# # Rework of the start-up: merged conditioning load, PE warm-up matmuls, first weight load on the Activation queue, and tile 1's split activations moved off GpSimd

A Trainium2 kernel in raw Bass, reviewed for correctness before it was run.

## The reference

~~~python
import numpy as np
import jax
import jax.numpy as jnp
def _softmax(x, axis=-1):
    return jax.nn.softmax(x, axis=axis)
def _gelu(x):
    return jax.nn.gelu(x, approximate=True)
def _silu(x):
    return jax.nn.silu(x)
def _sigmoid(x):
    return jax.nn.sigmoid(x)
def _layernorm(x, axis=-1, eps=1e-05):
    m = jnp.mean(x, axis=axis, keepdims=True)
    v = jnp.var(x, axis=axis, keepdims=True)
    return (x - m) / jnp.sqrt(v + eps)
def _scatter_add(tgt, idx, src, axis=0):
    return tgt.at[idx].add(src)
def _segment_sum(src, seg, n):
    return jax.ops.segment_sum(src, seg, n)
kernel_name = 'mk_cond_seq_d1_seqx_r4_389f8b'
def setup_inputs(seed: int=0):
    np.random.seed(seed)
    _w = jnp.asarray
    def _rec_inputs():
        import jax
        import jax.numpy as jnp
        _rk = jax.random.key(seed)
        x = -0.0003929 + 0.9999 * jax.random.normal(jax.random.fold_in(_rk, 1), (32, 256, 256), jnp.float32)
        _lenS = 256 - jax.random.randint(jax.random.fold_in(_rk, 7), (32,), 0, max(1, 256 // 4) + 1, jnp.int32)
        _lenS2 = 256 - jax.random.randint(jax.random.fold_in(_rk, 8), (32,), 0, max(1, 256 // 4) + 1, jnp.int32)
        cond_256 = -0.0209273 + 1.04763 * jax.random.normal(jax.random.fold_in(_rk, 11), (32, 64), jnp.float32)
        return (x, cond_256)
    x, cond_256 = _rec_inputs()
    def _L0_cond_setup():
        import jax, jax.numpy as jnp
        import numpy as np
        EPS = 1e-06
        def act_quant(x):
            scale = 127.0 / jnp.clip(jnp.max(jnp.abs(x), axis=-1, keepdims=True), 1e-05, None)
            return jnp.clip(jnp.round(x * scale), -128.0, 127.0) / scale
        def weight_quant(w):
            scale = 1.0 / jnp.clip(jnp.mean(jnp.abs(w)), 1e-05, None)
            return jnp.clip(jnp.round(w * scale), -1.0, 1.0) / scale
        key = jax.random.key(seed)
        k0, k1, k2, k3, k4 = jax.random.split(key, 5)
        B, S, D, FF, C = (4, 1024, 256, 1024, 64)
        return {'x': jax.random.normal(k0, (B, S, D), jnp.float32), 'cond': jax.random.normal(k1, (B, C), jnp.float32), 'norm_w': jax.random.normal(k2, (D, C), jnp.float32) * 0.02, 'up_w': jax.random.normal(k3, (2 * FF, D), jnp.float32) * 0.02, 'down_w': jax.random.normal(k4, (D, FF), jnp.float32) * 0.02}
    _L0_cond_all = _L0_cond_setup()
    _L0_cond_in = {k: v for k, v in _L0_cond_all.items() if k in ('norm_w', 'up_w', 'down_w')}
    del _L0_cond_all
    return {'x': x, 'cond_256': cond_256, 'L0_cond_norm_w': _L0_cond_in['norm_w'], 'L0_cond_up_w': _L0_cond_in['up_w'], 'L0_cond_down_w': _L0_cond_in['down_w']}
def reference(x, cond_256, L0_cond_norm_w, L0_cond_up_w, L0_cond_down_w):
    import jax
    import jax.numpy as jnp
    def _L0_cond_ref(x, cond, norm_w, up_w, down_w):
        import jax, jax.numpy as jnp
        import numpy as np
        EPS = 1e-06
        def act_quant(x):
            scale = 127.0 / jnp.clip(jnp.max(jnp.abs(x), axis=-1, keepdims=True), 1e-05, None)
            return jnp.clip(jnp.round(x * scale), -128.0, 127.0) / scale
        def weight_quant(w):
            scale = 1.0 / jnp.clip(jnp.mean(jnp.abs(w)), 1e-05, None)
            return jnp.clip(jnp.round(w * scale), -1.0, 1.0) / scale
        scale = cond @ norm_w.T + 1.0
        ms = jnp.mean(x * x, axis=-1, keepdims=True)
        h = x * (scale[:, None, :] * jax.lax.rsqrt(ms + EPS))
        u = h @ up_w.T
        val, gate = jnp.split(u, 2, axis=-1)
        h = val * jax.nn.gelu(gate, approximate=False)
        hq = h + jax.lax.stop_gradient(act_quant(h) - h)
        wq = down_w + jax.lax.stop_gradient(weight_quant(down_w) - down_w)
        y = hq @ wq.T
        return y + x
    x = _L0_cond_ref(x, cond_256, L0_cond_norm_w, L0_cond_up_w, L0_cond_down_w)
    return x
_drawn_inputs = setup_inputs
def setup_inputs(seed=0):
    import zlib
    import numpy as np
    out = dict(_drawn_inputs(seed))
    spreads = {}
    factors = {'cond_256': 8.0, 'L0_cond_norm_w': 8.0}
    for name, (base, spread) in spreads.items():
        noise = np.random.default_rng([zlib.crc32(name.encode()), seed]).standard_normal(out[name].shape)
        drawn = base * np.exp(spread * noise) if base else spread * noise
        out[name] = jnp.asarray(drawn.astype(out[name].dtype))
    for name, factor in factors.items():
        out[name] = (out[name] * factor).astype(out[name].dtype)
    return out
~~~

## The kernel before

This version passed the check below.

~~~python
from contextlib import ExitStack
import concourse.bass as bass
from concourse import mybir
P = 128
def build(nc, x, x_t, cond_t, norm_w_t, up_w_t, down_w_t, out):
    fp32, fp32r, bf16, i16 = mybir.dt.float32, mybir.dt.float32r, mybir.dt.bfloat16, mybir.dt.int16
    ALU, ACT, AX = mybir.AluOpType, mybir.ActivationFunctionType, mybir.AxisListType
    B, _, _, D = x.shape
    D = x.shape[3]
    TPB = x.shape[2]
    C = cond_t.shape[0]
    KD = D // P
    NP = up_w_t.shape[0]
    W = up_w_t.shape[4]
    FF = NP * W
    KF = FF // P
    TILES = B * TPB
    UNIT = 4
    UNITS = TILES // UNIT
    RMS_EPS = 1e-6
    CLIP = 1e-5
    ROUND = 1.5 * 2.0 ** 23
    LAG = 3
    ctx = ExitStack()
    with ctx:
        def sb(name, shape, dt):
            return ctx.enter_context(nc.sbuf_tensor(name, shape, dt))
        def ps(name, shape, dt):
            return ctx.enter_context(nc.psum_tensor(name, shape, dt))
        def sem(name):
            return ctx.enter_context(nc.semaphore(name))
        up_raw = sb("up_raw", [P, NP * 2, KD, W], fp32)
        up_hi = sb("up_hi", [P, NP * 2, KD, W], fp32r)
        up_lo = sb("up_lo", [P, NP * 2, KD, W], fp32r)
        down_raw = sb("down_raw", [P, KF, D], fp32)
        down_tmp = sb("down_tmp", [P, KF, D], fp32)
        down_t = sb("down_t", [P, KF, D], bf16)
        cond_sb = sb("cond_sb", [C, B], fp32)
        norm_sb = sb("norm_sb", [C, D], fp32)
        scale_t = sb("scale_t", [P, KD, B], fp32)
        ones = sb("ones", [P, P], fp32)
        ident = sb("ident", [P, P], bf16)
        minus_half = sb("minus_half", [P, 1], fp32)
        rms_eps = sb("rms_eps", [P, 1], fp32)
        abs_sum = sb("abs_sum", [P, 1], fp32)
        mean_abs = sb("mean_abs", [P, 1], fp32)
        down_scale = sb("down_scale", [P, 1], fp32)
        x_all = sb("x_all", [P, B, TPB, D], fp32)
        xt_in = [sb(f"xt_in{i}", [P, KD, TPB, P], fp32) for i in range(2)]
        scaled = [sb(f"scaled{i}", [P, KD, P], fp32) for i in range(2)]
        a_hi = [sb(f"a_hi{i}", [P, KD, P], fp32r) for i in range(2)]
        a_lo = [sb(f"a_lo{i}", [P, KD, P], fp32r) for i in range(2)]
        squares = [sb(f"squares{i}", [P, D], fp32) for i in range(2)]
        mean_sq = sb("mean_sq", [P, UNIT], fp32)
        mean_sq_eps = sb("mean_sq_eps", [P, UNIT], fp32)
        rstd = sb("rstd", [P, UNIT], fp32)
        gelu = [sb(f"gelu{i}", [P, W], fp32) for i in range(NP)]
        h = [sb(f"h{i}", [P, FF], fp32) for i in range(2)]
        h_max = sb("h_max", [P, UNIT], fp32)
        last_max = sb("last_max", [P, 3], fp32)
        q_step = sb("q_step", [P, UNIT], fp32)
        q_scale = sb("q_scale", [P, UNIT], fp32)
        y_scale = sb("y_scale", [P, 2 * UNIT], fp32)
        q_rounded = [sb(f"q_rounded{i}", [P, FF], fp32) for i in range(2)]
        q = [sb(f"q{i}", [P, FF], bf16) for i in range(2)]
        q_t = [sb(f"q_t{i}", [P, KF, P], bf16) for i in range(2 * UNIT)]
        y_sb = [sb(f"y_sb{i}", [P, TPB, D], fp32) for i in range(4)]
        p_gate = [ps(f"p_gate{i}", [P, W], fp32) for i in range(NP)]
        p_val = [ps(f"p_val{i}", [P, W], fp32) for i in range(NP)]
        p_y = [ps(f"p_y{i}", [P, 512], fp32) for i in range(4)]
        TAIL = TILES - UNIT - LAG
        p_tail = [p_y[1], p_y[0], p_y[2], p_y[3], p_gate[0], p_val[0], p_y[1]]
        p_last = [p_gate[1][:, :].bitcast(bf16), p_val[1][:, :].bitcast(bf16)]
        HALF = FF // 2
        LAST_AT = TILES - 3
        def y_bank(u, j):
            static = isinstance(u, int) and UNIT * u + j >= TAIL
            return p_tail[UNIT * u + j - TAIL] if static else p_y[j % 2]
        up_in = [sem(f"up_in{i}") for i in range(NP * 2 * KD)]
        down_in = sem("down_in")
        cond_in = sem("cond_in")
        norm_in = sem("norm_in")
        xt_landed = [sem(f"xt_landed{i}") for i in range(2)]
        x_landed = [sem(f"x_landed{i}") for i in range(2)]
        stored = [sem(f"stored{i}") for i in range(4)]
        consts_ready = sem("consts_ready")
        ident_ready = sem("ident_ready")
        pool_step = sem("pool_step")
        dve_step = sem("dve_step")
        last_step = sem("last_step")
        last_rounded = sem("last_rounded")
        last_q = [sem(f"last_q{i}") for i in range(2)]
        last_qt = [sem(f"last_qt{i}") for i in range(2)]
        last_qt_ready = [sem(f"last_qt_ready{i}") for i in range(2)]
        scale_done = sem("scale_done")
        scale_ready = sem("scale_ready")
        up_hi_ready = sem("up_hi_ready")
        up_lo_ready = sem("up_lo_ready")
        abs_ready = sem("abs_ready")
        total_done = sem("total_done")
        ternary_step = sem("ternary_step")
        down_ready = sem("down_ready")
        y_scale_ready = sem("y_scale_ready")
        first_a_ready = sem("first_a_ready")
        a_ready = sem("a_ready")
        a_hi_ready = sem("a_hi_ready")
        squares_done = sem("squares_done")
        rstd_ready = sem("rstd_ready")
        gate_done = sem("gate_done")
        val_done = sem("val_done")
        gelu_done = sem("gelu_done")
        h_done = sem("h_done")
        q_rounded_ready = sem("q_rounded_ready")
        q_ready = sem("q_ready")
        qt_landed = [sem(f"qt_landed{i}") for i in range(2 * UNIT)]
        y_done = sem("y_done")
        y_ready = sem("y_ready")
        def slot(u, j):
            return (j + UNIT, 1) if isinstance(u, int) and u == UNITS - 1 else (j, u + 1)
        def y_slot(u, i):
            return i + 2 if isinstance(u, int) and u == UNITS - 1 else i
        def units(eng, body, last=None):
            body(0, True)
            with eng.Fori(1, UNITS) as u:
                body(u, False)
        block = ctx.enter_context(nc.Block())
        @block.sync
        def _(sp):
            def load_xt(u, i):
                sp.dma_start(xt_in[i][:, :, :, :], x_t[bass.ds(2 * u + i, 1)]).then_inc(xt_landed[i], 16)
            def load_x(u, i):
                b = 2 * u + i
                sp.dma_start(x_all[:, bass.ds(b, 1), :, :],
                             x[bass.ds(b, 1)].rearrange("b p j d -> p b j d")).then_inc(x_landed[i], 16)
            def store(u, i):
                b = 2 * u + i
                n = y_slot(u, i)
                sp.wait_ge(y_ready, UNIT * u + TPB * i + TPB)
                sp.dma_start(out[bass.ds(b, 1)].rearrange("b p j d -> p b j d"),
                             y_sb[n][:, :, :].rearrange("p (b j) d -> p b j d", b=1)).then_inc(stored[n], 16)
            tiles = sp.alloc_register("tiles")
            def transpose(u, j):
                count = UNIT * u + j + 1
                if not isinstance(u, int):
                    sp.reg_mov(tiles, count)
                    count = tiles
                sp.wait_ge(q_ready, 1)
                sp.wait_ge(q_ready, count)
                n, _ = slot(u, j)
                sp.dma_start_transpose(q_t[n][:, :, :], q[j % 2][:, :]).then_inc(qt_landed[n], 16)
            def load_up(c):
                for k in range(KD):
                    sp.dma_start(up_raw[:, c, k, :], up_w_t[c // 2, c % 2, :, k, :]).then_inc(up_in[c * KD + k], 16)
            sp.dma_start(cond_sb[:, :], cond_t).then_inc(cond_in, 16)
            sp.dma_start(norm_sb[:, :], norm_w_t).then_inc(norm_in, 16)
            load_xt(0, 0)
            load_up(0)
            load_up(1)
            load_up(2)
            load_x(0, 0)
            load_up(3)
            sp.dma_start(down_raw[:, :, :], down_w_t).then_inc(down_in, 16)
            load_xt(0, 1)
            load_x(0, 1)
            def unit(u, first, last):
                for j in range(UNIT):
                    i = j // TPB
                    if j >= 1:
                        transpose(u, j - 1)
                    elif not first:
                        transpose(u - 1, UNIT - 1)
                    if j % TPB == 0 and not first and not last:
                        store(u - 1, i)
                    if j % TPB == TPB - 1 and not last:
                        if first:
                            sp.wait_ge(first_a_ready, 1)
                        sp.wait_ge(a_ready, UNIT * u + j)
                        sp.wait_ge(squares_done, UNIT * u + j)
                        load_xt(u + 1, i)
                        load_x(u + 1, i)
            unit(0, True, False)
            with sp.Fori(1, UNITS - 1) as u:
                unit(u, False, False)
            unit(UNITS - 1, False, True)
            for u in (UNITS - 2, UNITS - 1):
                for i in range(2):
                    store(u, i)
            for i in range(2):
                sp.wait_ge(stored[i], 16 * UNITS)
                sp.wait_ge(stored[i + 2], 16)
        @block.gpsimd
        def _(pool):
            pool.memset(ones[:, :], 1.0).then_inc(consts_ready, 1)
            pool.memset(minus_half[:, :], -0.5).then_inc(pool_step, 1)
            pool.memset(rms_eps[:, :], RMS_EPS).then_inc(pool_step, 1)
            pool.memset(ident[:, :], 0.0).then_inc(pool_step, 1)
            pool.wait_ge(pool_step, 3)
            pool.affine_select(out=ident[:, :], in_=ident[:, :], compare_op=ALU.not_equal, fill=1.0, base=0,
                               pattern=[[-1, P]], channel_multiplier=1).then_inc(ident_ready, 1)
            pool.wait_ge(scale_ready, 1)
            BEFORE, PER_TILE = 3, 3
            def tile(u, j, first):
                i, half, s = j // TPB, j % TPB, j % 2
                t = UNIT * u + j
                step = BEFORE + 1 + PER_TILE * (t - 1)
                b = 2 * u + i
                if half == 0:
                    pool.wait_ge(xt_landed[i], 16 * (u + 1))
                if not (first and j < 2):
                    pool.wait_ge(val_done, NP * (t - 1))
                scale = scale_t[:, :, bass.ds(b, 1)].to_broadcast([P, KD, P])
                def mean():
                    pool.wait_ge(squares_done, t + 1)
                    pool.tensor_tensor(mean_sq_eps[:, j:j + 1], mean_sq[:, j:j + 1], rms_eps[:, :],
                                       ALU.add).then_inc(pool_step, 1)
                def product():
                    pool.tensor_tensor(scaled[s][:, :, :], xt_in[i][:, :, half, :], scale,
                                       ALU.mult).then_inc(pool_step, 1)
                    pool.tensor_tensor(a_hi[s][:, :, :], xt_in[i][:, :, half, :], scale,
                                       ALU.mult).then_inc(pool_step, 1)
                def low_part():
                    pool.tensor_tensor(a_lo[s][:, :, :], scaled[s][:, :, :], a_hi[s][:, :, :].bitcast(fp32),
                                       ALU.subtract).then_inc(a_ready, 1)
                if first and j == 0:
                    mean()
                    pool.wait_ge(pool_step, BEFORE + 1)
                elif first:
                    product()
                    pool.wait_ge(pool_step, step + 2)
                    low_part()
                    mean()
                    pool.wait_ge(pool_step, step + 3)
                else:
                    mean()
                    product()
                    pool.wait_ge(pool_step, step + 3)
                    low_part()
                pool.tensor_tensor(rstd[:, j:j + 1], mean_sq_eps[:, j:j + 1], minus_half[:, :],
                                   ALU.pow).then_inc(rstd_ready, 1)
            def unit(u, first):
                for j in range(UNIT):
                    tile(u, j, first)
            units(pool, unit)
        @block.scalar
        def _(act):
            def square(u, j, first=False):
                if not (first and j < 2):
                    act.wait_ge(squares_done, UNIT * u + j - 1)
                i = j // TPB
                if j % TPB == 0:
                    act.wait_ge(x_landed[i], 16 * (u + 1))
                b = 2 * u + i
                act.activation(squares[j % 2][:, :], x_all[:, bass.ds(b, 1), j % TPB, :].rearrange("p b d -> p (b d)"), ACT.Square,
                               scale=D ** -0.5, accum_out=mean_sq[:, j:j + 1]).then_inc(squares_done, 1)
            def integers(u, j, first):
                t = UNIT * u + j
                act.wait_ge(q_rounded_ready, t + 1)
                if not (first and j < 2):
                    before = (u, j - 2) if j >= 2 else (u - 1, j - 2 + UNIT)
                    n, count = slot(*before)
                    act.wait_ge(qt_landed[n], 16 * count)
                act.activation(q[j % 2][:, :], q_rounded[j % 2][:, :], ACT.Copy, bias=-ROUND).then_inc(q_ready, 1)
            act.preload_act_table(ACT.Gelu)
            for c in range(NP * 2):
                for k in range(KD):
                    act.wait_ge(up_in[c * KD + k], 16)
                    act.activation(up_hi[:, c, k, :], up_raw[:, c, k, :], ACT.Copy).then_inc(up_hi_ready, 1)
                if c == 2:
                    square(0, 0, True)
            square(0, 1, True)
            def unit(u, first, last=False):
                for j in range(UNIT):
                    t = UNIT * u + j
                    act.wait_ge(rstd_ready, t + 1)
                    for c in range(NP):
                        act.wait_ge(gate_done, NP * t + c + 1)
                        if not (first and j == 0):
                            act.wait_ge(h_done, NP * (t - 1) + c + 1)
                        act.activation(gelu[c][:, :], p_gate[c][:, :], ACT.Gelu,
                                       scale=rstd[:, j:j + 1]).then_inc(gelu_done, 1)
                        if c == 0 and j >= 1:
                            integers(u, j - 1, first)
                        elif c == 0 and not first:
                            integers(u - 1, UNIT - 1, False)
                    if first and j == 0:
                        act.wait_ge(down_in, 16)
                        act.activation(down_tmp[:, :, :], down_raw[:, :, :], ACT.Abs,
                                       accum_out=abs_sum[:, :]).then_inc(abs_ready, 1)
                    if j + 2 < UNIT:
                        square(u, j + 2)
                    elif not last:
                        square(u + 1, j + 2 - UNIT)
            unit(0, True)
            with act.Fori(1, UNITS - 1) as u:
                unit(u, False)
            unit(UNITS - 1, False, last=True)
            act.wait_ge(last_rounded, 1)
            n, count = slot(UNITS - 1, UNIT - 3)
            act.wait_ge(qt_landed[n], 16 * count)
            act.activation(q[1][:, 0:HALF], q_rounded[1][:, 0:HALF], ACT.Copy, bias=-ROUND).then_inc(last_q[0], 1)
            act.wait_ge(last_qt[0], 1)
            act.activation(q_t[-1][:, 0:KF // 2, :], p_last[0][:, 0:HALF].rearrange("p (k t) -> p k t", t=P),
                           ACT.Copy).then_inc(last_qt_ready[0], 1)
        @block.vector
        def _(dve):
            for i in range(2):
                dve.sem_inc(stored[i], 16)
            dve.wait_ge(scale_done, 1)
            nc.vector.tensor_scalar(scale_t[:, :, :], p_y[0][:, 0:KD * B].rearrange("p (k b) -> p k b", k=KD),
                                    1.0, None, ALU.add).then_inc(scale_ready, 1)
            dve.wait_ge(xt_landed[0], 16)
            dve.wait_ge(scale_ready, 1)
            for k in range(KD):
                last = nc.vector.tensor_scalar(a_hi[0][:, k, :], xt_in[0][:, k, 0, :], scale_t[:, k, 0:1], None,
                                               ALU.mult)
            last.then_inc(a_hi_ready, 1)
            dve.wait_ge(a_hi_ready, 1)
            for k in range(KD):
                last = nc.vector.scalar_tensor_tensor(a_lo[0][:, k, :], xt_in[0][:, k, 0, :], scale_t[:, k, 0:1],
                                                      a_hi[0][:, k, :].bitcast(fp32),
                                                      op0=ALU.mult, op1=ALU.subtract)
            last.then_inc(first_a_ready, 1)
            for c in range(NP * 2 * KD):
                dve.wait_ge(up_hi_ready, c + 1)
                cols = (slice(None), c // KD, c % KD, slice(None))
                nc.vector.tensor_tensor(up_lo[cols], up_raw[cols], up_hi[cols].bitcast(fp32),
                                        ALU.subtract).then_inc(up_lo_ready, 1)
            def ternary(stage):
                if stage == 0:
                    dve.wait_ge(total_done, 1)
                    nc.vector.tensor_scalar(mean_abs[:, :], p_y[1][:, 0:1], 1.0 / (FF * D), CLIP,
                                            ALU.mult, ALU.max).then_inc(ternary_step, 1)
                    dve.wait_ge(ternary_step, 1)
                    nc.vector.reciprocal(down_scale[:, :], mean_abs[:, :]).then_inc(ternary_step, 1)
                    dve.wait_ge(ternary_step, 2)
                    nc.vector.tensor_scalar(down_tmp[:, :, :], down_raw[:, :, :], down_scale[:, 0:1], ROUND,
                                            ALU.mult, ALU.add).then_inc(ternary_step, 1)
                if stage == 1:
                    dve.wait_ge(ternary_step, 3)
                    nc.vector.tensor_scalar(down_tmp[:, :, :], down_tmp[:, :, :], ROUND, 1.0,
                                            ALU.subtract, ALU.min).then_inc(ternary_step, 1)
                if stage == 2:
                    dve.wait_ge(ternary_step, 4)
                    nc.vector.tensor_scalar(down_t[:, :, :], down_tmp[:, :, :], -1.0, None,
                                            ALU.max).then_inc(down_ready, 1)
            PER_TILE = 3
            def finish(u, j):
                i, half = j // TPB, j % TPB
                t = UNIT * u + j
                dve.wait_ge(y_done, t + 1)
                dve.wait_ge(y_scale_ready, t + 1)
                n, m = y_slot(u, i), slot(u, j)[0]
                if half == 0 and n == i:
                    dve.wait_ge(stored[i], 16 * (u + 1))
                nc.vector.scalar_tensor_tensor(y_sb[n][:, half, :], y_bank(u, j)[:, 0:D], y_scale[:, m:m + 1],
                                               x_all[:, bass.ds(2 * u + i, 1), half, :].rearrange("p b d -> p (b d)"),
                                               op0=ALU.mult, op1=ALU.add).then_inc(y_ready, 1)
            def last_quantised(t, s):
                j = t % UNIT
                dve.wait_ge(h_done, NP * (t + 1))
                nc.vector.tensor_reduce(last_max[:, 2:3], h[s][:, HALF:FF], axis=AX.X, op=ALU.max,
                                        apply_absolute_value=True).then_inc(last_step, 1)
                dve.wait_ge(last_step, 3)
                nc.vector.tensor_scalar(q_step[:, j:j + 1], last_max[:, 2:3], last_max[:, 1:2], 1.0 / 127.0,
                                        ALU.max, ALU.mult).then_inc(last_step, 1)
                dve.wait_ge(last_step, 4)
                nc.vector.reciprocal(q_scale[:, j:j + 1], q_step[:, j:j + 1]).then_inc(last_step, 1)
                dve.wait_ge(q_ready, t - 1)
                dve.wait_ge(last_step, 5)
                for half, done in ((0, last_rounded), (1, last_step)):
                    cols = slice(half * HALF, (half + 1) * HALF)
                    nc.vector.tensor_scalar(q_rounded[s][:, cols], h[s][:, cols], q_scale[:, j:j + 1], ROUND,
                                            ALU.mult, ALU.add).then_inc(done, 1)
                m = slot(t // UNIT, j)[0]
                nc.vector.tensor_scalar(y_scale[:, m:m + 1], q_step[:, j:j + 1], mean_abs[:, 0:1], None,
                                        ALU.mult).then_inc(y_scale_ready, 1)
                n, count = slot(t // UNIT, j - 2)
                dve.wait_ge(qt_landed[n], 16 * count)
                dve.wait_ge(last_step, 6)
                nc.vector.tensor_scalar(q[s][:, HALF:FF], q_rounded[s][:, HALF:FF], ROUND, None,
                                        ALU.subtract).then_inc(last_q[1], 1)
            def unit(u, first, last=False):
                for j in range(UNIT):
                    t, s = UNIT * u + j, j % 2
                    step = PER_TILE * t
                    dve.wait_ge(rstd_ready, t + 1)
                    for c in range(NP):
                        dve.wait_ge(val_done, NP * t + c + 1)
                        dve.wait_ge(gelu_done, NP * t + c + 1)
                        nc.vector.scalar_tensor_tensor(h[s][:, c * W:(c + 1) * W], p_val[c][:, :],
                                                       rstd[:, j:j + 1], gelu[c][:, :],
                                                       op0=ALU.mult, op1=ALU.mult).then_inc(h_done, 1)
                        if first and j == 1 and c == 0:
                            ternary(1)
                        if last and j == UNIT - 1 and c == 0:
                            dve.wait_ge(h_done, NP * t + 1)
                            nc.vector.tensor_reduce(last_max[:, 0:1], h[s][:, 0:HALF], axis=AX.X, op=ALU.max,
                                                    apply_absolute_value=True).then_inc(last_step, 1)
                            dve.wait_ge(last_step, 1)
                            nc.vector.tensor_scalar(last_max[:, 1:2], last_max[:, 0:1], CLIP, None,
                                                    ALU.max).then_inc(last_step, 1)
                        if c == 0 and not last:
                            if j >= LAG:
                                finish(u, j - LAG)
                            elif not first:
                                finish(u - 1, j - LAG + UNIT)
                    if last and j == UNIT - 1:
                        last_quantised(t, s)
                        break
                    dve.wait_ge(h_done, NP * (t + 1))
                    nc.vector.tensor_reduce(h_max[:, j:j + 1], h[s][:, :], axis=AX.X, op=ALU.max,
                                            apply_absolute_value=True).then_inc(dve_step, 1)
                    dve.wait_ge(dve_step, step + 1)
                    nc.vector.tensor_scalar(q_step[:, j:j + 1], h_max[:, j:j + 1], CLIP, 1.0 / 127.0,
                                            ALU.max, ALU.mult).then_inc(dve_step, 1)
                    dve.wait_ge(dve_step, step + 2)
                    nc.vector.reciprocal(q_scale[:, j:j + 1], q_step[:, j:j + 1]).then_inc(dve_step, 1)
                    if not (first and j < 2):
                        dve.wait_ge(q_ready, t - 1)
                    dve.wait_ge(dve_step, step + 3)
                    nc.vector.tensor_scalar(q_rounded[s][:, :], h[s][:, :], q_scale[:, j:j + 1], ROUND,
                                            ALU.mult, ALU.add).then_inc(q_rounded_ready, 1)
                    if first and j == 0:
                        ternary(0)
                    if first and j == 1:
                        ternary(2)
                    m = slot(u, j)[0]
                    nc.vector.tensor_scalar(y_scale[:, m:m + 1], q_step[:, j:j + 1], mean_abs[:, 0:1], None,
                                            ALU.mult).then_inc(y_scale_ready, 1)
            unit(0, True)
            with dve.Fori(1, UNITS - 1) as u:
                unit(u, False)
            unit(UNITS - 1, False, last=True)
            for t in range(TAIL, TILES):
                finish(t // UNIT, t % UNIT)
                if t == TAIL:
                    dve.wait_ge(last_qt[1], 1)
                    nc.vector.tensor_copy(q_t[-1][:, KF // 2:KF, :],
                                          p_last[1][:, 0:HALF].rearrange("p (k t) -> p k t", t=P)
                                          ).then_inc(last_qt_ready[1], 1)
        @block.tensor
        def _(pe):
            pe.wait_ge(cond_in, 16)
            pe.wait_ge(norm_in, 16)
            for k in range(KD):
                last = nc.tensor.matmul(p_y[0][:, k * B:(k + 1) * B], norm_sb[:, k * P:(k + 1) * P], cond_sb[:, :],
                                        start=True, stop=True)
            last.then_inc(scale_done, 1)
            def up(u, j, c, first):
                s = j % 2
                t = UNIT * u + j
                if c == 0:
                    if first and j == 0:
                        pe.wait_ge(first_a_ready, 1)
                    else:
                        pe.wait_ge(a_ready, t)
                for which, bank, done, read in ((0, p_gate[c], gate_done, gelu_done), (1, p_val[c], val_done, h_done)):
                    col = 2 * c + which
                    if not (first and j == 0):
                        pe.wait_ge(read, NP * (t - 1) + c + 1)
                    products = [(a_lo[s], up_hi, up_hi_ready), (a_hi[s], up_lo, up_lo_ready), (a_hi[s], up_hi, None)]
                    for n, (a, w, part) in enumerate(products):
                        for k in range(KD):
                            if first and j == 0 and part is not None:
                                pe.wait_ge(part, col * KD + k + 1)
                            last = nc.tensor.matmul(bank[:, :], a[:, k, :], w[:, col, k, :],
                                                    start=(n == 0 and k == 0),
                                                    stop=(n == len(products) - 1 and k == KD - 1))
                    last.then_inc(done, 1)
            def down(u, j, first):
                t = UNIT * u + j
                n, count = slot(u, j)
                by_halves = n == len(q_t) - 1
                if not by_halves:
                    pe.wait_ge(qt_landed[n], 16 * count)
                bank = y_bank(u, j)
                if bank in p_gate:
                    pe.wait_ge(gelu_done, NP * (TILES - 1) + p_gate.index(bank) + 1)
                elif bank in p_val:
                    pe.wait_ge(h_done, NP * (TILES - 1) + p_val.index(bank) + 1)
                elif by_halves:
                    pe.wait_ge(y_ready, TAIL + 1)
                elif bank in p_y[:2] and not (first and j < 2):
                    pe.wait_ge(y_ready, t - 1)
                if first and j == 0:
                    pe.wait_ge(down_ready, 1)
                for k in range(KF):
                    if by_halves and k % (KF // 2) == 0:
                        pe.wait_ge(last_qt_ready[k // (KF // 2)], 1)
                    last = nc.tensor.matmul(bank[:, 0:D], q_t[n][:, k, :], down_t[:, k, :],
                                            start=(k == 0), stop=(k == KF - 1))
                last.then_inc(y_done, 1)
            def unit(u, first, last=False):
                for j in range(UNIT):
                    up(u, j, 0, first)
                    if last:
                        pass
                    elif j >= LAG:
                        down(u, j - LAG, first)
                    elif not first:
                        down(u - 1, j - LAG + UNIT, False)
                    if first and j == 1:
                        pe.wait_ge(consts_ready, 1)
                        pe.wait_ge(abs_ready, 1)
                        nc.tensor.matmul(p_y[1][:, 0:1], ones[:, :], abs_sum[:, :], start=True,
                                         stop=True).then_inc(total_done, 1)
                    up(u, j, 1, first)
            unit(0, True)
            with pe.Fori(1, UNITS - 1) as u:
                unit(u, False)
            unit(UNITS - 1, False, last=True)
            for t in range(TAIL, TILES):
                if t == LAST_AT:
                    pe.wait_ge(ident_ready, 1)
                    for half in range(2):
                        pe.wait_ge(last_q[half], 1)
                        for k in range(KF // 2):
                            col = half * HALF + k * P
                            last = nc.tensor.transpose(p_last[half][:, k * P:(k + 1) * P], q[1][:, col:col + P],
                                                       ident[:, :])
                        last.then_inc(last_qt[half], 1)
                down(t // UNIT, t % UNIT, False)
def kernel(x, cond_256, L0_cond_norm_w, L0_cond_up_w, L0_cond_down_w):
    import numpy as np
    import concourse.bacc as bacc
    from concourse.bass_utils import run_bass_kernel_spmd
    B, S, D = x.shape
    KD, TPB = D // P, S // P
    FF = L0_cond_down_w.shape[1]
    W = 512
    tokens = np.ascontiguousarray(x).reshape(B, P, TPB, D)
    laid = {
        "x": tokens,
        "x_t": np.ascontiguousarray(tokens.reshape(B, P, TPB, KD, P).transpose(0, 4, 3, 2, 1)),
        "cond_t": np.ascontiguousarray(np.asarray(cond_256).T),
        "norm_w_t": np.ascontiguousarray(np.asarray(L0_cond_norm_w).T),
        "up_w_t": np.ascontiguousarray(
            np.asarray(L0_cond_up_w).reshape(2, FF // W, W, KD, P)[::-1].transpose(1, 0, 4, 3, 2)),
        "down_w_t": np.ascontiguousarray(np.asarray(L0_cond_down_w).reshape(D, FF // P, P).transpose(2, 1, 0)),
    }
    nc = bacc.Bacc("TRN2", target_bir_lowering=False, num_devices=1)
    args = [nc.dram_tensor(name, a.shape, mybir.dt.from_np(a.dtype), kind="ExternalInput").ap()
            for name, a in laid.items()]
    out = nc.dram_tensor("out", (B, P, TPB, D), mybir.dt.float32, kind="ExternalOutput").ap()
    build(nc, *args, out)
    r = run_bass_kernel_spmd(nc, [laid], core_ids=[0])
    return r.results[0]["out"].reshape(B, S, D)
~~~

## The change

The change shortens the time before the first up-projection. It merges the condition and norm weights into one DMA, issues the first up-weight block from the Activation queue, and keeps TensorE busy with dummy matmuls while data arrives. The high and low fp32r parts of tiles 0 and 1 come from VectorE and ScalarE, and GpSimd starts producing them at tile 2. For those two tiles the matmuls are reordered so that products needing only `up_hi` run first and the `up_lo` products close each group.

~~~diff
--- before.py
+++ after.py
@@ -1,15 +1,15 @@
 from contextlib import ExitStack
 import concourse.bass as bass
 from concourse import mybir
 P = 128
-def build(nc, x, x_t, cond_t, norm_w_t, up_w_t, down_w_t, out):
+def build(nc, x, x_t, cond_norm, up_w_t, down_w_t, out):
     fp32, fp32r, bf16, i16 = mybir.dt.float32, mybir.dt.float32r, mybir.dt.bfloat16, mybir.dt.int16
     ALU, ACT, AX = mybir.AluOpType, mybir.ActivationFunctionType, mybir.AxisListType
     B, _, _, D = x.shape
     D = x.shape[3]
     TPB = x.shape[2]
-    C = cond_t.shape[0]
+    C = cond_norm.shape[0]
     KD = D // P
     NP = up_w_t.shape[0]
     W = up_w_t.shape[4]
     FF = NP * W
@@ -34,10 +34,10 @@
         up_lo = sb("up_lo", [P, NP * 2, KD, W], fp32r)
         down_raw = sb("down_raw", [P, KF, D], fp32)
         down_tmp = sb("down_tmp", [P, KF, D], fp32)
         down_t = sb("down_t", [P, KF, D], bf16)
-        cond_sb = sb("cond_sb", [C, B], fp32)
-        norm_sb = sb("norm_sb", [C, D], fp32)
+        cond_norm_sb = sb("cond_norm_sb", [C, B + D], fp32)
+        warm = sb("warm", [P, 256], bf16)
         scale_t = sb("scale_t", [P, KD, B], fp32)
         ones = sb("ones", [P, P], fp32)
         ident = sb("ident", [P, P], bf16)
         minus_half = sb("minus_half", [P, 1], fp32)
@@ -77,10 +77,10 @@
             static = isinstance(u, int) and UNIT * u + j >= TAIL
             return p_tail[UNIT * u + j - TAIL] if static else p_y[j % 2]
         up_in = [sem(f"up_in{i}") for i in range(NP * 2 * KD)]
         down_in = sem("down_in")
-        cond_in = sem("cond_in")
-        norm_in = sem("norm_in")
+        cond_norm_in = sem("cond_norm_in")
+        warm_ready = sem("warm_ready")
         xt_landed = [sem(f"xt_landed{i}") for i in range(2)]
         x_landed = [sem(f"x_landed{i}") for i in range(2)]
         stored = [sem(f"stored{i}") for i in range(4)]
         consts_ready = sem("consts_ready")
@@ -103,8 +103,9 @@
         y_scale_ready = sem("y_scale_ready")
         first_a_ready = sem("first_a_ready")
         a_ready = sem("a_ready")
         a_hi_ready = sem("a_hi_ready")
+        second_a_hi_ready = sem("second_a_hi_ready")
         squares_done = sem("squares_done")
         rstd_ready = sem("rstd_ready")
         gate_done = sem("gate_done")
         val_done = sem("val_done")
@@ -150,12 +151,10 @@
                 sp.dma_start_transpose(q_t[n][:, :, :], q[j % 2][:, :]).then_inc(qt_landed[n], 16)
             def load_up(c):
                 for k in range(KD):
                     sp.dma_start(up_raw[:, c, k, :], up_w_t[c // 2, c % 2, :, k, :]).then_inc(up_in[c * KD + k], 16)
-            sp.dma_start(cond_sb[:, :], cond_t).then_inc(cond_in, 16)
-            sp.dma_start(norm_sb[:, :], norm_w_t).then_inc(norm_in, 16)
+            sp.dma_start(cond_norm_sb[:, :], cond_norm).then_inc(cond_norm_in, 16)
             load_xt(0, 0)
-            load_up(0)
             load_up(1)
             load_up(2)
             load_x(0, 0)
             load_up(3)
@@ -171,11 +170,12 @@
                         transpose(u - 1, UNIT - 1)
                     if j % TPB == 0 and not first and not last:
                         store(u - 1, i)
                     if j % TPB == TPB - 1 and not last:
-                        if first:
-                            sp.wait_ge(first_a_ready, 1)
-                        sp.wait_ge(a_ready, UNIT * u + j)
+                        if first and j == 1:
+                            sp.wait_ge(first_a_ready, 2)
+                        else:
+                            sp.wait_ge(a_ready, UNIT * u + j - 1)
                         sp.wait_ge(squares_done, UNIT * u + j)
                         load_xt(u + 1, i)
                         load_x(u + 1, i)
             unit(0, True, False)
@@ -197,17 +197,18 @@
             pool.wait_ge(pool_step, 3)
             pool.affine_select(out=ident[:, :], in_=ident[:, :], compare_op=ALU.not_equal, fill=1.0, base=0,
                                pattern=[[-1, P]], channel_multiplier=1).then_inc(ident_ready, 1)
             pool.wait_ge(scale_ready, 1)
-            BEFORE, PER_TILE = 3, 3
+            BEFORE, PER_TILE = 3 + 2, 3
             def tile(u, j, first):
                 i, half, s = j // TPB, j % TPB, j % 2
                 t = UNIT * u + j
-                step = BEFORE + 1 + PER_TILE * (t - 1)
+                step = BEFORE + PER_TILE * (t - 2)
                 b = 2 * u + i
-                if half == 0:
+                by_others = first and j < 2
+                if half == 0 and not by_others:
                     pool.wait_ge(xt_landed[i], 16 * (u + 1))
-                if not (first and j < 2):
+                if not by_others:
                     pool.wait_ge(val_done, NP * (t - 1))
                 scale = scale_t[:, :, bass.ds(b, 1)].to_broadcast([P, KD, P])
                 def mean():
                     pool.wait_ge(squares_done, t + 1)
@@ -220,17 +221,11 @@
                                        ALU.mult).then_inc(pool_step, 1)
                 def low_part():
                     pool.tensor_tensor(a_lo[s][:, :, :], scaled[s][:, :, :], a_hi[s][:, :, :].bitcast(fp32),
                                        ALU.subtract).then_inc(a_ready, 1)
-                if first and j == 0:
+                if by_others:
                     mean()
-                    pool.wait_ge(pool_step, BEFORE + 1)
-                elif first:
-                    product()
-                    pool.wait_ge(pool_step, step + 2)
-                    low_part()
-                    mean()
-                    pool.wait_ge(pool_step, step + 3)
+                    pool.wait_ge(pool_step, BEFORE - 1 + j)
                 else:
                     mean()
                     product()
                     pool.wait_ge(pool_step, step + 3)
@@ -259,16 +254,22 @@
                     before = (u, j - 2) if j >= 2 else (u - 1, j - 2 + UNIT)
                     n, count = slot(*before)
                     act.wait_ge(qt_landed[n], 16 * count)
                 act.activation(q[j % 2][:, :], q_rounded[j % 2][:, :], ACT.Copy, bias=-ROUND).then_inc(q_ready, 1)
+            for k in range(KD):
+                act.dma_start(up_raw[:, 0, k, :], up_w_t[0, 0, :, k, :]).then_inc(up_in[k], 16)
             act.preload_act_table(ACT.Gelu)
             for c in range(NP * 2):
                 for k in range(KD):
                     act.wait_ge(up_in[c * KD + k], 16)
                     act.activation(up_hi[:, c, k, :], up_raw[:, c, k, :], ACT.Copy).then_inc(up_hi_ready, 1)
                 if c == 2:
                     square(0, 0, True)
-            square(0, 1, True)
+            act.wait_ge(xt_landed[0], 16)
+            act.wait_ge(scale_ready, 1)
+            for k in range(KD):
+                last = act.activation(a_hi[1][:, k, :], xt_in[0][:, k, 1, :], ACT.Copy, scale=scale_t[:, k, 0:1])
+            last.then_inc(second_a_hi_ready, 1)
             def unit(u, first, last=False):
                 for j in range(UNIT):
                     t = UNIT * u + j
                     act.wait_ge(rstd_ready, t + 1)
@@ -281,8 +282,10 @@
                         if c == 0 and j >= 1:
                             integers(u, j - 1, first)
                         elif c == 0 and not first:
                             integers(u - 1, UNIT - 1, False)
+                        elif c == 0:
+                            square(0, 1, True)
                     if first and j == 0:
                         act.wait_ge(down_in, 16)
                         act.activation(down_tmp[:, :, :], down_raw[:, :, :], ACT.Abs,
                                        accum_out=abs_sum[:, :]).then_inc(abs_ready, 1)
@@ -302,30 +305,34 @@
             act.activation(q_t[-1][:, 0:KF // 2, :], p_last[0][:, 0:HALF].rearrange("p (k t) -> p k t", t=P),
                            ACT.Copy).then_inc(last_qt_ready[0], 1)
         @block.vector
         def _(dve):
+            nc.vector.memset(warm[:, :], 0.0).then_inc(warm_ready, 1)
             for i in range(2):
                 dve.sem_inc(stored[i], 16)
             dve.wait_ge(scale_done, 1)
             nc.vector.tensor_scalar(scale_t[:, :, :], p_y[0][:, 0:KD * B].rearrange("p (k b) -> p k b", k=KD),
                                     1.0, None, ALU.add).then_inc(scale_ready, 1)
             dve.wait_ge(xt_landed[0], 16)
             dve.wait_ge(scale_ready, 1)
             for k in range(KD):
-                last = nc.vector.tensor_scalar(a_hi[0][:, k, :], xt_in[0][:, k, 0, :], scale_t[:, k, 0:1], None,
-                                               ALU.mult)
-            last.then_inc(a_hi_ready, 1)
-            dve.wait_ge(a_hi_ready, 1)
-            for k in range(KD):
-                last = nc.vector.scalar_tensor_tensor(a_lo[0][:, k, :], xt_in[0][:, k, 0, :], scale_t[:, k, 0:1],
-                                                      a_hi[0][:, k, :].bitcast(fp32),
-                                                      op0=ALU.mult, op1=ALU.subtract)
-            last.then_inc(first_a_ready, 1)
+                nc.vector.tensor_scalar(a_hi[0][:, k, :], xt_in[0][:, k, 0, :], scale_t[:, k, 0:1], None,
+                                        ALU.mult).then_inc(a_hi_ready, 1)
+            def low_part(j):
+                for k in range(KD):
+                    last = nc.vector.scalar_tensor_tensor(a_lo[j][:, k, :], xt_in[0][:, k, j, :], scale_t[:, k, 0:1],
+                                                          a_hi[j][:, k, :].bitcast(fp32),
+                                                          op0=ALU.mult, op1=ALU.subtract)
+                last.then_inc(first_a_ready, 1)
+            dve.wait_ge(a_hi_ready, KD)
+            low_part(0)
             for c in range(NP * 2 * KD):
                 dve.wait_ge(up_hi_ready, c + 1)
                 cols = (slice(None), c // KD, c % KD, slice(None))
                 nc.vector.tensor_tensor(up_lo[cols], up_raw[cols], up_hi[cols].bitcast(fp32),
                                         ALU.subtract).then_inc(up_lo_ready, 1)
+            dve.wait_ge(second_a_hi_ready, 1)
+            low_part(1)
             def ternary(stage):
                 if stage == 0:
                     dve.wait_ge(total_done, 1)
                     nc.vector.tensor_scalar(mean_abs[:, :], p_y[1][:, 0:1], 1.0 / (FF * D), CLIP,
@@ -439,31 +446,56 @@
                                           p_last[1][:, 0:HALF].rearrange("p (k t) -> p k t", t=P)
                                           ).then_inc(last_qt_ready[1], 1)
         @block.tensor
         def _(pe):
-            pe.wait_ge(cond_in, 16)
-            pe.wait_ge(norm_in, 16)
+            def keep_busy(times):
+                for _ in range(times):
+                    nc.tensor.matmul(p_y[2][:, 0:256], warm[:, 0:P], warm[:, :], start=True, stop=True)
+            pe.wait_ge(warm_ready, 1)
+            keep_busy(7)
+            pe.wait_ge(cond_norm_in, 16)
             for k in range(KD):
-                last = nc.tensor.matmul(p_y[0][:, k * B:(k + 1) * B], norm_sb[:, k * P:(k + 1) * P], cond_sb[:, :],
-                                        start=True, stop=True)
+                last = nc.tensor.matmul(p_y[0][:, k * B:(k + 1) * B], cond_norm_sb[:, B + k * P:B + (k + 1) * P],
+                                        cond_norm_sb[:, 0:B], start=True, stop=True)
             last.then_inc(scale_done, 1)
+            keep_busy(4)
+            def up_first(j, c):
+                banks = ((2 * c, p_gate[c], gelu_done), (2 * c + 1, p_val[c], h_done))
+                for col, bank, read in banks:
+                    if j == 1:
+                        pe.wait_ge(read, c + 1)
+                    for a in (a_hi, a_lo):
+                        for k in range(KD):
+                            if j == 0 and a is a_hi:
+                                pe.wait_ge(a_hi_ready, k + 1)
+                                pe.wait_ge(up_hi_ready, col * KD + k + 1)
+                            elif a is a_hi:
+                                pe.wait_ge(second_a_hi_ready, 1)
+                            else:
+                                pe.wait_ge(first_a_ready, j + 1)
+                            nc.tensor.matmul(bank[:, :], a[j][:, k, :], up_hi[:, col, k, :],
+                                             start=(a is a_hi and k == 0), stop=False)
+                for (col, bank, _), done in zip(banks, (gate_done, val_done)):
+                    for k in range(KD):
+                        if j == 0:
+                            pe.wait_ge(up_lo_ready, col * KD + k + 1)
+                        last = nc.tensor.matmul(bank[:, :], a_hi[j][:, k, :], up_lo[:, col, k, :],
+                                                start=False, stop=(k == KD - 1))
+                    last.then_inc(done, 1)
             def up(u, j, c, first):
+                if first and j < 2:
+                    up_first(j, c)
+                    return
                 s = j % 2
                 t = UNIT * u + j
                 if c == 0:
-                    if first and j == 0:
-                        pe.wait_ge(first_a_ready, 1)
-                    else:
-                        pe.wait_ge(a_ready, t)
+                    pe.wait_ge(a_ready, t - 1)
                 for which, bank, done, read in ((0, p_gate[c], gate_done, gelu_done), (1, p_val[c], val_done, h_done)):
                     col = 2 * c + which
-                    if not (first and j == 0):
-                        pe.wait_ge(read, NP * (t - 1) + c + 1)
-                    products = [(a_lo[s], up_hi, up_hi_ready), (a_hi[s], up_lo, up_lo_ready), (a_hi[s], up_hi, None)]
-                    for n, (a, w, part) in enumerate(products):
+                    pe.wait_ge(read, NP * (t - 1) + c + 1)
+                    products = [(a_lo[s], up_hi), (a_hi[s], up_lo), (a_hi[s], up_hi)]
+                    for n, (a, w) in enumerate(products):
                         for k in range(KD):
-                            if first and j == 0 and part is not None:
-                                pe.wait_ge(part, col * KD + k + 1)
                             last = nc.tensor.matmul(bank[:, :], a[:, k, :], w[:, col, k, :],
                                                     start=(n == 0 and k == 0),
                                                     stop=(n == len(products) - 1 and k == KD - 1))
                     last.then_inc(done, 1)
@@ -531,10 +563,9 @@
     tokens = np.ascontiguousarray(x).reshape(B, P, TPB, D)
     laid = {
         "x": tokens,
         "x_t": np.ascontiguousarray(tokens.reshape(B, P, TPB, KD, P).transpose(0, 4, 3, 2, 1)),
-        "cond_t": np.ascontiguousarray(np.asarray(cond_256).T),
-        "norm_w_t": np.ascontiguousarray(np.asarray(L0_cond_norm_w).T),
+        "cond_norm": np.ascontiguousarray(np.concatenate([np.asarray(cond_256).T, np.asarray(L0_cond_norm_w).T], axis=1)),
         "up_w_t": np.ascontiguousarray(
             np.asarray(L0_cond_up_w).reshape(2, FF // W, W, KD, P)[::-1].transpose(1, 0, 4, 3, 2)),
         "down_w_t": np.ascontiguousarray(np.asarray(L0_cond_down_w).reshape(D, FF // P, P).transpose(2, 1, 0)),
     }
~~~

## The check

The check is the build for the chip, then a run in the instruction-level simulator with its race detector on. The run must end, and the outputs must be finite and agree with the reference within bounds. The ways it can end:

A. it passes
B. a data race: two accesses to the same memory (SBUF, PSUM or DRAM) that nothing orders, a PSUM bank conflict among them
C. a semaphore race: a wait that different increments can meet, or an increment or clear that is not ordered with a wait and can change what the wait sees
D. deadlock or hang: instructions wait on each other for ever, whether the build finds the cycle, the simulator stops, or the run times out
E. NaN or inf turns up in an output or on the way
F. wrong values: finite, but they differ from the reference by more than the check allows
G. a read of memory that was never written or still holds another tile's data, or an access out of bounds
H. the build refuses the kernel: no space, an operand or instruction that the hardware rules do not allow, or a check of the builder such as low-precision accumulation
I. the chip stops the program with an error

## The review, before the run

Sizes: B=32, D=256, KD=2, NP=2, W=512, KF=8, 64 tiles in 16 units of 4.

**`a_ready` renumbering.** GpSimd now increments it only for t>=2, so the count after tile t is t-1. PE waits `pe.wait_ge(a_ready, t - 1)`; at t=2 that is 1. SP reloads `xt_in[i]` after `a_ready >= UNIT * u + j - 1`, with j=1 or 3 the last tile using the buffer. Both match.

**`pool_step`.** Three memsets, then one `mean()` each for tiles 0 and 1. The waits `BEFORE - 1 + j` are 4 and 5. Before tile t the count is 5+3(t-2), and each later tile adds three before `step + 3`. At t=2 the wait is 8, which is exact.

**`xt_in[0]` reuse.** For batch 0 the readers are VectorE (`a_hi[0]`, both `low_part` calls) and ScalarE (`a_hi[1]`). SP waits `first_a_ready >= 2`. `low_part(1)` runs after `dve.wait_ge(second_a_hi_ready, 1)`, so ScalarE's reads are covered too. Both engines wait for `xt_landed[0]` at 16 before the second load can be issued, and GpSimd next waits for 32. No wait can be met by the wrong DMA.

**`a_hi`/`a_lo` handover to GpSimd.** At t=2 it waits for `val_done >= 2`, and at t=3 for 4, so PE has finished tile 0 or tile 1. PE itself waited on `first_a_ready >= j + 1`, so VectorE's read of `a_hi[j]` precedes the overwrite. Only the last of two ScalarE copies increments `second_a_hi_ready`. This relies on in-order completion, as VectorE's `last.then_inc` already did.

**`up_first`.** Gate and value groups interleave but sit in different PSUM banks. `start` is set only on the first `a_hi` matmul of each bank, and `stop` on the last `up_lo` one. For j=0 every `up_hi` and `up_lo` slice is waited on by `col * KD + k + 1`; after both halves all eight have been seen, so j=1 needs no weight wait. For j=1 the bank waits are `gelu_done` and `h_done >= c+1`, equal to the general NP*(t-1)+c+1. Each call adds one to `gate_done` and one to `val_done`.

**Warm-up.** `warm` is cleared by VectorE before `pe.wait_ge(warm_ready, 1)`. The dummy products go to `p_y[2]`, which is next used at tile 59 by PE itself with a start flag. VectorE reads `p_y[0]` meanwhile, a different bank. All eight banks were already allocated and none is added.

**Deadlock.** `square(0, 1, True)` now follows the first GELU, which needs `rstd_ready >= 1` and `gate_done >= 1`. Of the squares, tile 0's `rstd` needs only `square(0, 0)`, and tile 0's matmuls need nothing from tile 1's square. GpSimd blocks for `squares_done >= 2` until then, and nothing on the path to that GELU depends on it. `low_part(1)` waits on ScalarE work that precedes ScalarE's first unit. SP issues every initial load without waiting. No cycle appears.

**Squares.** `square(0, 2)` waits for one square, so `squares[0]` is free. SP's `squares_done >= 1` still proves the `x_landed[0]` wait was passed.

**Loads and layout.** `cond_norm` is [64, 288], with the condition in columns 0:32 and weights from 32; the matmul slices agree. `up_w_t[0, 0, :, k, :]` is [128, 512] and uses `up_in[k]`, which SP no longer touches since `load_up(0)` is gone. Argument order matches `laid`. SBUF grows by about 512 bytes to roughly 195 KiB, under the 208 KiB that the Trainium skill's SBUF page gives as usable.

**Numerics.** Tile 1 uses batch 0, so `scale_t[:, k, 0:1]` is right. The low part subtracts whatever high part was stored, so ScalarE's rounding is compensated. Accumulation order changes only fp32 last bits.

**Least trusted place.** `act.activation(a_hi[1]..., ACT.Copy, scale=scale_t[:, k, 0:1])` is the first Copy here with a per-partition scale. The Trainium skill's ScalarE page allows a [128,1] scale operand, and `bias` stays at its default, as in the existing `up_hi` copies. ScalarE already wrote fp32r with Copy.

Chances: A 91%, B 3%, C 1%, D 1%, E 0.5%, F 1.5%, G 0.5%, H 1%, I 0.5%.

Forecast: A

## The result

The version passed the check. It also gave the right result on a Trainium2 chip.

## Which parts matter

Each of these was run through the same check:

- the change without its part at lines 224 to 270 (from `if first and j == 0:`) of the kernel before: deadlocked ("DeadlockException: Deadlock detected! / simulate(): machine quiescent with 36 timeline(s) still parked — deadlock: /   core 0 I-1037: parked on DeviceAcquire { device: Engine { engine: PE, component: WAIT_STAGE }, role: OTHER, parts: DeviceParts { mask: 65535, mode: 0 } }")

## Why

**The run with a part left out.** It restored the old GpSimd branch and the old ScalarE start-up, and kept everything else. SP's `load_up(0)` stayed removed, so with ScalarE's `act.dma_start(up_raw[:, 0, k, :], up_w_t[0, 0, :, k, :]).then_inc(up_in[k], 16)` also gone, nothing increments `up_in[0]`.

In code order, ScalarE's first wait is then `act.wait_ge(up_in[c * KD + k], 16)` at c=0, k=0, and it has no supplier. VectorE finishes `low_part(0)` and waits for `up_hi_ready`. PE finishes the warm-up and conditioning products and waits for the same semaphore in `up_first`. GpSimd waits for `squares_done`, whose first increment comes after ScalarE's c=2 copies. SP waits for `q_ready`. All five stand behind one missing increment. The tool text names a PE timeline and does not name `up_in`; the chain is read from the code.

That mixed version has further stalls behind the first. The old branch waits for `BEFORE + 1`, now 6, when three memsets and one `mean()` have given 4. Nothing increments `second_a_hi_ready` either. The run therefore shows that this part supplies increments the rest needs. It does not test each wait.

**`a_ready`.** GpSimd increments it only from tile 2, 62 times over 64 tiles. `pe.wait_ge(a_ready, t - 1)` asks for 62 at tile 63. Had the wait stayed at `t`, the last tile would ask for 63 and never proceed (not run).

**`pool_step`.** Tiles 0 and 1 leave 5, so `BEFORE, PER_TILE = 3 + 2, 3` makes tile 2 wait for 8, after one add and two products. With `BEFORE` left at 3 the wait would be 6, met by `mean()` alone, and `low_part()` would no longer be ordered behind the products (not run).

**`xt_in[0]`.** VectorE and ScalarE now read it for tile 1. `low_part(1)` follows `second_a_hi_ready`, and SP waits for `sp.wait_ge(first_a_ready, 2)`. A second chain gives the same order. SP first waits for `q_ready >= 1`. That increment follows ScalarE's tile-1 GELU, which follows PE's tile-1 gate group, and that group itself waits for `first_a_ready >= 2`. A 1 in SP's wait would thus still leave the data ordered (not run).

**PSUM groups.** The reorder issues `a_hi` × `up_hi` first, and `start=(a is a_hi and k == 0)` moved with it. On a chip, a start left on the `a_lo` product would overwrite the main product and give wrong values (not run). Gate and value groups are open together but in different banks.

**Squares.** `square(0, 1, True)` now follows tile 0's first GELU. That GELU needs `rstd` of tile 0, which of the squares needs only `square(0, 0)`, and tile 0's first gate group, which needs no square. GpSimd's wait for two squares comes after it has issued that `rstd`, so there is no cycle.

**Not settled.** No run shows whether the warm-up matmuls or the earlier first load save time, or whether the warm-up could be removed or the first load put back on SP's queue safely.

## On a chip

The result states that the chip also gave the right output, so correctness is not left open for the inputs used. The gain from the warm-up stays open: the TensorE page of the Trainium skill says the array's clock depends on a free-running activity window, and no timing is shown.

## The review in hindsight

The forecast was right. The deciding work was counting the shifted semaphores: `a_ready` as t-1, `pool_step` as 5+3(t-2), and the move of `square(0, 1, True)` checked against what the first GELU needs. The remark that `up_in[k]` is no longer touched by SP identifies the link that the run with a part left out broke: the load must exist on exactly one queue.

The review was right about `xt_in[0]`, where it rested on SP's `first_a_ready >= 2`; it left unsaid that SP's earlier `q_ready` wait already implies it. The conclusion is the same, but the protection is double there, so that wait needed less scrutiny than the `a_ready` and `pool_step` counts. The place named as least trusted, the ScalarE Copy with a per-partition scale, held in the simulator and on the chip.

## What to carry to other kernels

When the first trips of a pipeline move to other engines, recompute every counted wait from the new total and check the last trip as well as the first. When a load moves to another queue, confirm that each increment its waits count still has exactly one supplier: with both the old and the new load missing, the run above deadlocked. When a PSUM group's products are reordered, check that the start flag sits on whichever matmul of the group is now issued first, since a matmul with that flag clears the written bits of its bank in the quadrants it writes and overwrites, and check that no other group is open there.
